# Reordering weight splitting across tables with dedicated part buffers, moving output stores to the scalar queue, and a shorter final combine

A Trainium2 kernel in raw Bass, reviewed for correctness before it was run.

## The reference

~~~python
import numpy as np
import jax
import jax.numpy as jnp
def _softmax(x, axis=-1):
    return jax.nn.softmax(x, axis=axis)
def _gelu(x):
    return jax.nn.gelu(x, approximate=True)
def _silu(x):
    return jax.nn.silu(x)
def _sigmoid(x):
    return jax.nn.sigmoid(x)
def _layernorm(x, axis=-1, eps=1e-05):
    m = jnp.mean(x, axis=axis, keepdims=True)
    v = jnp.var(x, axis=axis, keepdims=True)
    return (x - m) / jnp.sqrt(v + eps)
def _scatter_add(tgt, idx, src, axis=0):
    return tgt.at[idx].add(src)
def _segment_sum(src, seg, n):
    return jax.ops.segment_sum(src, seg, n)
kernel_name = 'mk_rec_standalone_d1_rec_r8_ec5f32'
def setup_inputs(seed: int=0):
    np.random.seed(seed)
    _w = jnp.asarray
    def _rec_inputs():
        import jax
        import jax.numpy as jnp
        _rk = jax.random.key(seed)
        r_x0 = jax.random.bernoulli(jax.random.fold_in(_rk, 1), 1e-05, (1024, 12500)).astype(jnp.float32)
        r_x1 = jax.random.bernoulli(jax.random.fold_in(_rk, 2), 2e-05, (1024, 6250)).astype(jnp.float32)
        r_x2 = jax.random.bernoulli(jax.random.fold_in(_rk, 3), 5e-05, (1024, 2500)).astype(jnp.float32)
        r_x3 = jax.random.bernoulli(jax.random.fold_in(_rk, 4), 0.0001, (1024, 1250)).astype(jnp.float32)
        r_x4 = jax.random.bernoulli(jax.random.fold_in(_rk, 5), 0.0002, (1024, 625)).astype(jnp.float32)
        r_x5 = jax.random.bernoulli(jax.random.fold_in(_rk, 6), 0.0005, (1024, 250)).astype(jnp.float32)
        r_x6 = jax.random.bernoulli(jax.random.fold_in(_rk, 7), 0.001, (1024, 1000)).astype(jnp.float32)
        r_x7 = jax.random.bernoulli(jax.random.fold_in(_rk, 8), 0.002, (1024, 500)).astype(jnp.float32)
        r_x8 = jax.random.bernoulli(jax.random.fold_in(_rk, 9), 0.005, (1024, 200)).astype(jnp.float32)
        r_x9 = jax.random.bernoulli(jax.random.fold_in(_rk, 10), 0.01, (1024, 100)).astype(jnp.float32)
        return (r_x0, r_x1, r_x2, r_x3, r_x4, r_x5, r_x6, r_x7, r_x8, r_x9)
    r_x0, r_x1, r_x2, r_x3, r_x4, r_x5, r_x6, r_x7, r_x8, r_x9 = _rec_inputs()
    def _L0_rec_setup():
        import jax, jax.numpy as jnp
        import numpy as np
        VOCABS = [12500, 6250, 2500, 1250, 625, 250, 1000, 500, 200, 100]
        BATCH = 1024
        EMB_DIM = 64
        key = jax.random.key(seed)
        inp = {}
        for i, v in enumerate(VOCABS):
            key, k_idx, k_w = jax.random.split(key, 3)
            idx = jax.random.randint(k_idx, (BATCH,), 0, v)
            inp[f'x{i}'] = jax.nn.one_hot(idx, v, dtype=jnp.float32)
            inp[f'w{i}'] = jax.random.normal(k_w, (v, EMB_DIM), dtype=jnp.float32) * 0.05
        return inp
    _L0_rec_all = _L0_rec_setup()
    _L0_rec_in = {k: v for k, v in _L0_rec_all.items() if k in ('w0', 'w1', 'w2', 'w3', 'w4', 'w5', 'w6', 'w7', 'w8', 'w9')}
    del _L0_rec_all
    return {'r_x0': r_x0, 'r_x1': r_x1, 'r_x2': r_x2, 'r_x3': r_x3, 'r_x4': r_x4, 'r_x5': r_x5, 'r_x6': r_x6, 'r_x7': r_x7, 'r_x8': r_x8, 'r_x9': r_x9, 'L0_rec_w0': _L0_rec_in['w0'], 'L0_rec_w1': _L0_rec_in['w1'], 'L0_rec_w2': _L0_rec_in['w2'], 'L0_rec_w3': _L0_rec_in['w3'], 'L0_rec_w4': _L0_rec_in['w4'], 'L0_rec_w5': _L0_rec_in['w5'], 'L0_rec_w6': _L0_rec_in['w6'], 'L0_rec_w7': _L0_rec_in['w7'], 'L0_rec_w8': _L0_rec_in['w8'], 'L0_rec_w9': _L0_rec_in['w9']}
def reference(r_x0, r_x1, r_x2, r_x3, r_x4, r_x5, r_x6, r_x7, r_x8, r_x9, L0_rec_w0, L0_rec_w1, L0_rec_w2, L0_rec_w3, L0_rec_w4, L0_rec_w5, L0_rec_w6, L0_rec_w7, L0_rec_w8, L0_rec_w9):
    import jax
    import jax.numpy as jnp
    def _L0_rec_ref(x0, x1, x2, x3, x4, x5, x6, x7, x8, x9, w0, w1, w2, w3, w4, w5, w6, w7, w8, w9):
        import jax, jax.numpy as jnp
        import numpy as np
        VOCABS = [12500, 6250, 2500, 1250, 625, 250, 1000, 500, 200, 100]
        BATCH = 1024
        EMB_DIM = 64
        xs = [x0, x1, x2, x3, x4, x5, x6, x7, x8, x9]
        ws = [w0, w1, w2, w3, w4, w5, w6, w7, w8, w9]
        embs = [jnp.dot(x, w) for x, w in zip(xs, ws)]
        emb_sum = embs[0]
        q_emb = jnp.dot(xs[0] ** 2, ws[0] ** 2)
        for i in range(1, len(xs)):
            emb_sum = emb_sum + embs[i]
            q_emb = q_emb + jnp.dot(xs[i] ** 2, ws[i] ** 2)
        fm_ans = 0.5 * (emb_sum ** 2 - q_emb)
        return jnp.concatenate([fm_ans] + embs, axis=-1)
    y = _L0_rec_ref(r_x0, r_x1, r_x2, r_x3, r_x4, r_x5, r_x6, r_x7, r_x8, r_x9, L0_rec_w0, L0_rec_w1, L0_rec_w2, L0_rec_w3, L0_rec_w4, L0_rec_w5, L0_rec_w6, L0_rec_w7, L0_rec_w8, L0_rec_w9)
    return y
_drawn_inputs = setup_inputs
def setup_inputs(seed=0):
    import zlib
    import numpy as np
    out = dict(_drawn_inputs(seed))
    spreads = {}
    factors = {}
    for name, (base, spread) in spreads.items():
        noise = np.random.default_rng([zlib.crc32(name.encode()), seed]).standard_normal(out[name].shape)
        drawn = base * np.exp(spread * noise) if base else spread * noise
        out[name] = jnp.asarray(drawn.astype(out[name].dtype))
    for name, factor in factors.items():
        out[name] = (out[name] * factor).astype(out[name].dtype)
    return out
~~~

## The kernel before

This version passed the check below.

~~~python
from contextlib import ExitStack
import concourse.bass as bass
from concourse import mybir
ALU = mybir.AluOpType
ACT = mybir.ActivationFunctionType
F32 = mybir.dt.float32
BF16 = mybir.dt.bfloat16
I32 = mybir.dt.int32
P = 128
D = 64
BATCH = 1024
NB = BATCH // P
PARTS = 6
PD = PARTS * D
VOCABS = [12500, 6250, 2500, 1250, 625, 250, 1000, 500, 200, 100]
NT = len(VOCABS)
TILES = [-(-v // P) for v in VOCABS]
ORDER = [
    (8, [[1, 1]]),
    (6, [[4, 4]]),
    (7, [[2, 2]]),
    (0, [[4, 3]] * 14),
    (4, [[3, 2]]),
    (1, [[4, 3]] * 7),
    (9, [[1]]),
    (2, [[2, 2]] * 5),
    (5, [[2]]),
    (3, [[4, 2], [3, 1]]),
]
SLOTS = 4
CHUNK = 4
GROUP = 8
NGROUPS = sum(len(groups) for _, groups in ORDER)
NCHUNKS = sum(len(g) for _, groups in ORDER for g in groups)
class Group:
    def __init__(self, table, index, chunk, tile, sizes):
        self.table, self.index, self.chunk, self.tile, self.sizes = table, index, chunk, tile, sizes
        self.tiles = sum(sizes)
        self.last = False
def plan():
    tables, index, chunk = [], 0, 0
    for table, sizes in ORDER:
        groups, tile = [], 0
        for s in sizes:
            groups.append(Group(table, index, chunk, tile, s))
            index, chunk, tile = index + 1, chunk + len(s), tile + sum(s)
        assert tile == TILES[table]
        groups[-1].last = True
        pairs = (len(groups) - 2) // 2
        looped = pairs > 1 and all(len(s) * 2 == SLOTS and s == sizes[0] for s in sizes)
        n = 2 * pairs if looped else 0
        tables.append((table, groups[0], groups[1:3] if looped else [], pairs if looped else 0,
                       groups[1 + n:], groups[-1]))
    return tables
def groups_in_order():
    index = chunk = 0
    for table, sizes in ORDER:
        for s in sizes:
            yield Group(table, index, chunk, 0, s)
            index, chunk = index + 1, chunk + len(s)
def rec_kernel(nc, xs, ws, out):
    tables = plan()
    chunks_before = [g.chunk for g in groups_in_order()]
    w_first = {}
    total = 0
    for t, _ in ORDER:
        w_first[t] = total
        total += TILES[t]
    x_dram = [x.rearrange("(p t) b -> p (t b)", p=P) for x in xs]
    w_dram = [w.rearrange("(p t) d -> p (t d)", p=P) for w in ws]
    with ExitStack() as ctx:
        def sb(name, shape, dt):
            return ctx.enter_context(nc.sbuf_tensor(name, shape, dt))
        def sem(name):
            return ctx.enter_context(nc.semaphore(name))
        sums = ctx.enter_context(nc.psum_tensor("sums", [P, NB, 512], F32))
        w_all = sb("w_all", [P, total * D], F32)
        x_ring = [sb(f"x_ring{s}", [P, CHUNK * BATCH], F32) for s in range(SLOTS)]
        parts = [sb(f"parts{i}", [P, GROUP, PD], BF16) for i in range(2)]
        w_now = sb("w_now", [P, GROUP, D], F32)
        w_rest = sb("w_rest", [P, GROUP, D], F32)
        w_square = sb("w_square", [P, GROUP, D], F32)
        q_rest = sb("q_rest", [P, GROUP, D], F32)
        differs = [sb(f"differs{i}", [P, CHUNK * BATCH], BF16) for i in range(2)]
        odd_counts = sb("odd_counts", [P, NCHUNKS], F32)
        odd_total = sb("odd_total", [P, 1], F32)
        odd_flag = sb("odd_flag", [1, 1], I32)
        ones = sb("ones", [P, 1], F32)
        zeros = sb("zeros", [P, P], BF16)
        stage = sb("stage", [P, NB, PD], F32)
        low_sum = sb("low_sum", [P, NB, D], F32)
        emb_sum = sb("emb_sum", [P, NB, D], F32)
        q_sum = sb("q_sum", [P, NB, 3 * D], F32)
        out_sb = sb("out_sb", [P, NT + 1, NB, D], F32)
        w_landed = [sem(f"w_landed{t}") for t in range(NT)]
        x_landed = [sem(f"x_landed{s}") for s in range(SLOTS)]
        x_multiplied = sem("x_multiplied")
        x_checked = sem("x_checked")
        w_copied = sem("w_copied")
        w_high = sem("w_high")
        w_middle = sem("w_middle")
        w_rested = sem("w_rested")
        squared = sem("squared")
        q_high = sem("q_high")
        q_middle = sem("q_middle")
        q_rested = sem("q_rested")
        w_low = sem("w_low")
        parts_ready = sem("parts_ready")
        constants = sem("constants")
        bank_summed = sem("bank_summed")
        even_copied = sem("even_copied")
        odd_copied = sem("odd_copied")
        combined = sem("combined")
        table_out = sem("table_out")
        stage_used = sem("stage_used")
        odd_ready = sem("odd_ready")
        odd_summed = sem("odd_summed")
        flag_ready = sem("flag_ready")
        stored = sem("stored")
        gx_landed = sem("gx_landed")
        gx_ready = sem("gx_ready")
        g_multiplied = sem("g_multiplied")
        g_added = sem("g_added")
        g_chain = sem("g_chain")
        g_done = sem("g_done")
        block = ctx.enter_context(nc.Block())
        def run(eng, table, step, between=None):
            _, head, pair, pairs, rest, _ = table
            step(head, 0, head.chunk, head.index)
            if between:
                between()
            if pairs:
                with eng.Fori(0, pairs) as i:
                    for group in pair:
                        step(group, i, group.chunk + SLOTS * i, group.index + 2 * i)
            for group in rest:
                step(group, 0, group.chunk, group.index)
        def wait_whole(eng, n, b):
            if b < NB - 1:
                eng.wait_ge(bank_summed, (NB - 1) * n + b + 1)
            else:
                last = tables[n][5]
                eng.wait_ge(x_multiplied, last.chunk + len(last.sizes))
        def w_tiles(group, i):
            at = (w_first[group.table] + group.tile + 2 * group.tiles * i) * D
            return w_all[:, bass.ds(at, group.tiles * D)].rearrange("p (t d) -> p t d", d=D)
        @block.sync
        def _(sp):
            def load(group, i, k, g):
                at = group.tile + 2 * group.tiles * i
                for c, n in enumerate(group.sizes):
                    slot = (group.chunk + c) % SLOTS
                    if group.chunk + c >= SLOTS:
                        sp.wait_ge(x_multiplied, k + (c + 1 - SLOTS))
                        sp.wait_ge(x_checked, k + (c + 1 - SLOTS))
                    sp.dma_start(x_ring[slot][:, 0:n * BATCH],
                                 x_dram[group.table][:, bass.ds(at * BATCH, n * BATCH)]
                                 ).then_inc(x_landed[slot], 16)
                    at = at + n
            for table in tables:
                run(sp, table, load)
            for n, (t, _) in enumerate(ORDER):
                sp.wait_ge(table_out, n + 1)
                sp.dma_start(out[t + 1], out_sb[:, t + 1, :, :]).then_inc(stored, 16)
            sp.wait_ge(table_out, NT + 1)
            sp.dma_start(out[0], out_sb[:, 0, :, :]).then_inc(stored, 16)
            sp.wait_ge(stored, 16 * (NT + 1))
            sp.wait_ge(flag_ready, 1)
            odd = sp.value_load(odd_flag[0:1, 0:1], min_val=0, max_val=1)
            with sp.If(odd != 0):
                for n, (t, _) in enumerate(ORDER):
                    base = w_first[t]
                    with sp.Fori(0, TILES[t]) as i:
                        sp.wait_ge(g_multiplied, base + i + 1)
                        sp.dma_start(x_ring[0][:, 0:BATCH],
                                     x_dram[t][:, bass.ds(i * BATCH, BATCH)]).then_inc(gx_landed, 16)
                sp.wait_ge(g_done, 1)
                for t in range(NT + 1):
                    sp.dma_start(out[t], out_sb[:, t, :, :]).then_inc(stored, 16)
                sp.wait_ge(stored, 2 * 16 * (NT + 1))
        @block.scalar
        def _(act):
            for t, _ in ORDER:
                act.dma_start(w_all[:, w_first[t] * D:(w_first[t] + TILES[t]) * D],
                              w_dram[t]).then_inc(w_landed[t], 16)
            def split(group, i, k, g):
                part = parts[group.index % 2][:, 0:group.tiles, :]
                if group.index >= 2:
                    act.wait_ge(x_multiplied, k - (group.chunk - chunks_before[group.index - 1]))
                act.wait_ge(w_copied, g + 1)
                nc.scalar.activation(part[:, :, 0:D], w_now[:, 0:group.tiles, :], ACT.Copy).then_inc(w_high, 1)
                act.wait_ge(squared, g + 1)
                nc.scalar.activation(part[:, :, 3 * D:4 * D], w_square[:, 0:group.tiles, :],
                                     ACT.Copy).then_inc(q_high, 1)
                act.wait_ge(w_rested, g + 1)
                nc.scalar.activation(part[:, :, D:2 * D], w_rest[:, 0:group.tiles, :],
                                     ACT.Copy).then_inc(w_middle, 1)
                act.wait_ge(q_rested, g + 1)
                nc.scalar.activation(part[:, :, 4 * D:5 * D], q_rest[:, 0:group.tiles, :],
                                     ACT.Copy).then_inc(q_middle, 1)
            def to_stage(n):
                if n:
                    act.wait_ge(stage_used, n)
                for b in range(0, NB, 2):
                    wait_whole(act, n, b)
                    nc.scalar.activation(stage[:, b, :], sums[:, b, 0:PD], ACT.Copy
                                         ).then_inc(even_copied, 1)
            for n, table in enumerate(tables):
                run(act, table, split, (lambda m=n - 1: to_stage(m)) if n else None)
            to_stage(NT - 1)
        @block.gpsimd
        def _(pool):
            def split(group, i, k, g):
                part = parts[group.index % 2][:, 0:group.tiles, :]
                w = w_now[:, 0:group.tiles, :]
                rest, square = w_rest[:, 0:group.tiles, :], w_square[:, 0:group.tiles, :]
                qrest = q_rest[:, 0:group.tiles, :]
                if group.index:
                    pool.wait_ge(parts_ready, g)
                pool.wait_ge(w_landed[group.table], 16)
                nc.gpsimd.tensor_copy(w, w_tiles(group, i)).then_inc(w_copied, 1)
                pool.wait_ge(w_copied, g + 1)
                nc.gpsimd.tensor_tensor(square, w, w, ALU.mult).then_inc(squared, 1)
                pool.wait_ge(w_high, g + 1)
                nc.gpsimd.tensor_tensor(rest, w, part[:, :, 0:D], ALU.subtract).then_inc(w_rested, 1)
                pool.wait_ge(q_high, g + 1)
                nc.gpsimd.tensor_tensor(qrest, square, part[:, :, 3 * D:4 * D], ALU.subtract
                                        ).then_inc(q_rested, 1)
                pool.wait_ge(w_middle, g + 1)
                nc.gpsimd.tensor_tensor(part[:, :, 2 * D:3 * D], rest, part[:, :, D:2 * D],
                                        ALU.subtract).then_inc(w_low, 1)
                pool.wait_ge(q_middle, g + 1)
                nc.gpsimd.tensor_tensor(part[:, :, 5 * D:6 * D], qrest, part[:, :, 4 * D:5 * D],
                                        ALU.subtract).then_inc(parts_ready, 1)
            for table in tables:
                run(pool, table, split)
        @block.tensor
        def _(pe):
            def multiply(group, i, k, g):
                part = parts[group.index % 2]
                pe.wait_ge(w_low, g + 1)
                pe.wait_ge(parts_ready, g + 1)
                tile = 0
                for c, n in enumerate(group.sizes):
                    slot = (group.chunk + c) % SLOTS
                    pe.wait_ge(x_landed[slot], 16 * ((group.chunk + c) // SLOTS + 1 + i))
                    x = x_ring[slot][:, :].bitcast(BF16).rearrange("p (t b h) -> p t b h", h=2, b=BATCH)
                    for t in range(n):
                        tile += 1
                        whole = group.last and tile == group.tiles
                        for b in range(NB):
                            last = nc.tensor.matmul(sums[:, b, 0:PD], x[:, t, b * P:(b + 1) * P, 1],
                                                    part[:, tile - 1, :], start=False, stop=False,
                                                    skip_group_check=True)
                            if whole and b < NB - 1:
                                last.then_inc(bank_summed, 1)
                    last.then_inc(x_multiplied, 1)
            pe.wait_ge(constants, 1)
            for n, table in enumerate(tables):
                for b in range(NB):
                    if n:
                        pe.wait_ge(odd_copied if b % 2 else even_copied,
                                   NB // 2 * (n - 1) + b // 2 + 1)
                    nc.tensor.matmul(sums[:, b, PD:PD + 1], zeros[:, :], zeros[:, 0:1],
                                     start=True, stop=True, skip_group_check=True)
                run(pe, table, multiply)
            pe.wait_ge(constants, 2)
            pe.wait_ge(even_copied, NB // 2 * NT)
            pe.wait_ge(odd_ready, 1)
            nc.tensor.matmul(sums[0:1, 0, PD:PD + 1], odd_total[:, :], ones[:, :], start=True,
                             stop=True, skip_group_check=True).then_inc(odd_summed, 1)
            pe.wait_ge(flag_ready, 1)
            odd = pe.value_load(odd_flag[0:1, 0:1], min_val=0, max_val=1)
            with pe.If(odd != 0):
                w_tile, wq_tile = w_rest[:, 0, :], w_square[:, 0, :]
                for t, _ in ORDER:
                    base = w_first[t]
                    with pe.Fori(0, TILES[t]) as i:
                        pe.wait_ge(gx_landed, 16 * (base + i + 1))
                        pe.wait_ge(gx_ready, base + i + 1)
                        for b in range(NB):
                            nc.tensor.matmul(sums[:, b, 0:D], x_ring[0][:, b * P:(b + 1) * P],
                                             w_tile, start=True, stop=True, skip_group_check=True)
                            last = nc.tensor.matmul(sums[:, b, D:2 * D], x_ring[1][:, b * P:(b + 1) * P],
                                                    wq_tile, start=False, stop=True,
                                                    skip_group_check=True)
                        last.then_inc(g_multiplied, 1)
        @block.vector
        def _(dve):
            nc.vector.memset(zeros[:, :], 0.0).then_inc(constants, 1)
            nc.vector.memset(ones[:, :], 1.0).then_inc(constants, 1)
            nc.vector.memset(emb_sum[:, :, :], 0.0).then_inc(constants, 1)
            nc.vector.memset(q_sum[:, :, :], 0.0).then_inc(constants, 1)
            def check(group, i, k, g):
                for c, n in enumerate(group.sizes):
                    slot = (group.chunk + c) % SLOTS
                    dve.wait_ge(x_landed[slot], 16 * ((group.chunk + c) // SLOTS + 1 + i))
                    if group.chunk + c >= 2:
                        dve.wait_ge(x_checked, k + c - 1)
                    x = x_ring[slot][:, 0:n * BATCH]
                    nc.vector.scalar_tensor_tensor(out=differs[(group.chunk + c) % 2][:, 0:n * BATCH], in0=x, scalar=0.0,
                                                   in1=x, op0=ALU.is_gt, op1=ALU.not_equal,
                                                   accum_out=odd_counts[:, bass.ds(k + c, 1)]
                                                   ).then_inc(x_checked, 1)
            chain = [0]
            def link(ins, done):
                ins.then_inc(done, 1)
                chain[0] += 1
                dve.wait_ge(done, chain[0])
            def to_stage(n):
                for b in range(1, NB, 2):
                    wait_whole(dve, n, b)
                    nc.vector.tensor_copy(stage[:, b, :], sums[:, b, 0:PD]).then_inc(odd_copied, 1)
            def combine(n):
                t = ORDER[n][0]
                emb = out_sb[:, t + 1, :, :]
                if n == 0:
                    dve.wait_ge(constants, 4)
                dve.wait_ge(even_copied, NB // 2 * (n + 1))
                dve.wait_ge(odd_copied, NB // 2 * (n + 1))
                link(nc.vector.tensor_tensor(low_sum[:, :, :], stage[:, :, D:2 * D],
                                             stage[:, :, 2 * D:3 * D], ALU.add), combined)
                link(nc.vector.tensor_tensor(emb, low_sum[:, :, :], stage[:, :, 0:D], ALU.add), combined)
                link(nc.vector.tensor_tensor(q_sum[:, :, :], q_sum[:, :, :], stage[:, :, 3 * D:6 * D],
                                             ALU.add), combined)
                nc.vector.tensor_tensor(emb_sum[:, :, :], emb_sum[:, :, :], emb, ALU.add
                                        ).then_inc(stage_used, 1)
                dve.wait_ge(stage_used, n + 1)
                nc.vector.nop().then_inc(table_out, 1)
            for n, table in enumerate(tables):
                run(dve, table, check, (lambda m=n - 1: combine(m)) if n else None)
                to_stage(n)
            dve.wait_ge(x_checked, NCHUNKS)
            nc.vector.tensor_reduce(odd_total[:, :], odd_counts[:, :], mybir.AxisListType.X,
                                    ALU.add).then_inc(odd_ready, 1)
            combine(NT - 1)
            fm = out_sb[:, 0, :, :]
            link(nc.vector.tensor_tensor(low_sum[:, :, :], q_sum[:, :, D:2 * D],
                                         q_sum[:, :, 2 * D:3 * D], ALU.add), combined)
            link(nc.vector.tensor_tensor(low_sum[:, :, :], low_sum[:, :, :], q_sum[:, :, 0:D],
                                         ALU.add), combined)
            link(nc.vector.tensor_tensor(fm, emb_sum[:, :, :], emb_sum[:, :, :], ALU.mult), combined)
            link(nc.vector.tensor_tensor(fm, fm, low_sum[:, :, :], ALU.subtract), combined)
            nc.vector.tensor_scalar(fm, fm, 0.5, None, ALU.mult).then_inc(table_out, 1)
            dve.wait_ge(odd_summed, 1)
            nc.vector.tensor_scalar(odd_flag[0:1, 0:1], sums[0:1, 0, PD:PD + 1], 1.0, None,
                                    ALU.min).then_inc(flag_ready, 1)
            dve.wait_ge(flag_ready, 1)
            odd = dve.value_load(odd_flag[0:1, 0:1], min_val=0, max_val=1)
            with dve.If(odd != 0):
                steps = [0]
                def g_link(ins):
                    ins.then_inc(g_chain, 1)
                    steps[0] += 1
                    dve.wait_ge(g_chain, steps[0])
                q = q_sum[:, :, 0:D]
                dve.wait_ge(stored, 16 * (NT + 1))
                dve.wait_ge(x_multiplied, NCHUNKS)
                dve.wait_ge(parts_ready, NGROUPS)
                nc.vector.nop().then_inc(g_multiplied, 1)
                g_link(nc.vector.memset(q_sum[:, :, :], 0.0))
                g_link(nc.vector.memset(emb_sum[:, :, :], 0.0))
                for t, _ in ORDER:
                    base = w_first[t]
                    emb = out_sb[:, t + 1, :, :]
                    g_link(nc.vector.memset(emb, 0.0))
                    with dve.Fori(0, TILES[t]) as i:
                        dve.wait_ge(gx_landed, 16 * (base + i + 1))
                        w = w_all[:, bass.ds((base + i) * D, D)]
                        nc.vector.tensor_tensor(x_ring[1][:, 0:BATCH], x_ring[0][:, 0:BATCH],
                                                x_ring[0][:, 0:BATCH], ALU.mult)
                        nc.vector.tensor_tensor(w_square[:, 0, :], w, w, ALU.mult)
                        nc.vector.tensor_copy(w_rest[:, 0, :], w).then_inc(gx_ready, 1)
                        dve.wait_ge(g_multiplied, base + i + 2)
                        nc.vector.tensor_tensor(emb, emb, sums[:, :, 0:D], ALU.add)
                        nc.vector.tensor_tensor(q, q, sums[:, :, D:2 * D], ALU.add).then_inc(g_added, 1)
                        dve.wait_ge(g_added, base + i + 1)
                    g_link(nc.vector.tensor_tensor(emb_sum[:, :, :], emb_sum[:, :, :], emb, ALU.add))
                g_link(nc.vector.tensor_tensor(fm, emb_sum[:, :, :], emb_sum[:, :, :], ALU.mult))
                g_link(nc.vector.tensor_tensor(fm, fm, q, ALU.subtract))
                nc.vector.tensor_scalar(fm, fm, 0.5, None, ALU.mult).then_inc(g_done, 1)
def kernel(**inputs):
    import numpy as _np
    import concourse.bacc as _bacc
    from concourse.bass_utils import run_bass_kernel_spmd as _run
    nc = _bacc.Bacc("TRN2", target_bir_lowering=False, num_devices=1)
    arrays, xs, ws = {}, [], []
    for i, tiles in enumerate(TILES):
        x, w = _np.asarray(inputs[f"r_x{i}"]), _np.asarray(inputs[f"L0_rec_w{i}"])
        pad = ((0, tiles * P - VOCABS[i]), (0, 0))
        for name, a, aps in ((f"in_x{i}_dram", x.T, xs), (f"in_w{i}_dram", w, ws)):
            a = _np.ascontiguousarray(_np.pad(a, pad))
            arrays[name] = a
            aps.append(nc.dram_tensor(name, a.shape, F32, kind="ExternalInput").ap())
    out = nc.dram_tensor("out_0_dram", (NT + 1, P, NB, D), F32, kind="ExternalOutput").ap()
    rec_kernel(nc, xs, ws, out)
    r = _run(nc, [arrays], core_ids=[0])
    got = r.results[0]["out_0_dram"]
    return _np.ascontiguousarray(got.transpose(2, 1, 0, 3).reshape(BATCH, (NT + 1) * D))
~~~

## The change

The change lets the scalar and GpSimd engines split weights ahead of the tensor engine. A STEPS list interleaves loads, head splits, remaining splits and PSUM evacuation, and every single-group table gets its own parts buffer, while tables 0, 1, 2 and 3 alternate between two shared ones. Table outputs are stored from the scalar queue as soon as they are combined. The last table is reduced straight from PSUM, with its q work divided over the scalar, GpSimd and vector engines, to shorten the tail.

~~~diff
--- before.py
+++ after.py
@@ -26,42 +26,65 @@
     (2, [[2, 2]] * 5),
     (5, [[2]]),
     (3, [[4, 2], [3, 1]]),
 ]
+STEPS = [
+    ("load", 8), ("load", 6), ("load", 7), ("load", 0), ("load", 4),
+    ("head", 8), ("head", 6), ("stage", 8), ("head", 7), ("stage", 6), ("head", 0), ("stage", 7),
+    ("load", 1), ("load", 9), ("head", 4), ("rest", 0), ("head", 1), ("stage", 0), ("stage", 4),
+    ("load", 2), ("load", 5), ("head", 9), ("rest", 1), ("head", 2), ("stage", 1), ("stage", 9),
+    ("load", 3), ("head", 5), ("rest", 2), ("head", 3), ("stage", 2), ("stage", 5), ("rest", 3),
+]
 SLOTS = 4
 CHUNK = 4
 GROUP = 8
 NGROUPS = sum(len(groups) for _, groups in ORDER)
 NCHUNKS = sum(len(g) for _, groups in ORDER for g in groups)
 class Group:
-    def __init__(self, table, index, chunk, tile, sizes):
-        self.table, self.index, self.chunk, self.tile, self.sizes = table, index, chunk, tile, sizes
+    def __init__(self, table, chunk, tile, sizes):
+        self.table, self.chunk, self.tile, self.sizes = table, chunk, tile, sizes
         self.tiles = sum(sizes)
         self.last = False
+        self.split = self.buffer = self.free_after = None
+class Table:
+    def __init__(self, table, sizes, chunk):
+        self.table, self.groups, tile = table, [], 0
+        for s in sizes:
+            self.groups.append(Group(table, chunk, tile, s))
+            chunk, tile = chunk + len(s), tile + sum(s)
+        assert tile == TILES[table]
+        self.groups[-1].last = True
+        self.end = chunk
+        pairs = (len(sizes) - 2) // 2
+        self.pairs = pairs if pairs > 1 else 0
+        if self.pairs:
+            assert all(2 * len(s) == SLOTS and s == sizes[0] for s in sizes)
+        self.looped = self.groups[1:3] if self.pairs else []
+        self.straight = self.groups[1 + 2 * self.pairs:]
 def plan():
-    tables, index, chunk = [], 0, 0
-    for table, sizes in ORDER:
-        groups, tile = [], 0
-        for s in sizes:
-            groups.append(Group(table, index, chunk, tile, s))
-            index, chunk, tile = index + 1, chunk + len(s), tile + sum(s)
-        assert tile == TILES[table]
-        groups[-1].last = True
-        pairs = (len(groups) - 2) // 2
-        looped = pairs > 1 and all(len(s) * 2 == SLOTS and s == sizes[0] for s in sizes)
-        n = 2 * pairs if looped else 0
-        tables.append((table, groups[0], groups[1:3] if looped else [], pairs if looped else 0,
-                       groups[1 + n:], groups[-1]))
+    tables, chunk = {}, 0
+    for t, sizes in ORDER:
+        tables[t] = Table(t, sizes, chunk)
+        chunk = tables[t].end
+    split, shared = 0, []
+    for step, t in STEPS:
+        if step not in ("head", "rest"):
+            continue
+        for group in tables[t].groups[:1] if step == "head" else tables[t].groups[1:]:
+            group.split, split = split, split + 1
+            if len(tables[t].groups) == 1:
+                group.buffer = f"parts_of_{t}"
+                continue
+            group.buffer = f"parts{len(shared) % 2}"
+            if len(shared) >= 2:
+                before = shared[-2]
+                group.free_after = before.chunk + len(before.sizes)
+                if group in tables[t].looped:
+                    group.free_after = group.chunk - len(group.sizes)
+            shared.append(group)
     return tables
-def groups_in_order():
-    index = chunk = 0
-    for table, sizes in ORDER:
-        for s in sizes:
-            yield Group(table, index, chunk, 0, s)
-            index, chunk = index + 1, chunk + len(s)
 def rec_kernel(nc, xs, ws, out):
     tables = plan()
-    chunks_before = [g.chunk for g in groups_in_order()]
     w_first = {}
     total = 0
     for t, _ in ORDER:
         w_first[t] = total
@@ -75,14 +98,18 @@
             return ctx.enter_context(nc.semaphore(name))
         sums = ctx.enter_context(nc.psum_tensor("sums", [P, NB, 512], F32))
         w_all = sb("w_all", [P, total * D], F32)
         x_ring = [sb(f"x_ring{s}", [P, CHUNK * BATCH], F32) for s in range(SLOTS)]
-        parts = [sb(f"parts{i}", [P, GROUP, PD], BF16) for i in range(2)]
+        parts = {f"parts{i}": sb(f"parts{i}", [P, GROUP - 1, PD], BF16) for i in range(2)}
+        for t, table in tables.items():
+            if len(table.groups) == 1:
+                name = table.groups[0].buffer
+                parts[name] = sb(name, [P, TILES[t], PD], BF16)
         w_now = sb("w_now", [P, GROUP, D], F32)
         w_rest = sb("w_rest", [P, GROUP, D], F32)
         w_square = sb("w_square", [P, GROUP, D], F32)
         q_rest = sb("q_rest", [P, GROUP, D], F32)
-        differs = [sb(f"differs{i}", [P, CHUNK * BATCH], BF16) for i in range(2)]
+        differs = [sb(f"differs{i}", [P, CHUNK * BATCH], mybir.dt.uint8) for i in range(2)]
         odd_counts = sb("odd_counts", [P, NCHUNKS], F32)
         odd_total = sb("odd_total", [P, 1], F32)
         odd_flag = sb("odd_flag", [1, 1], I32)
         ones = sb("ones", [P, 1], F32)
@@ -90,8 +117,10 @@
         stage = sb("stage", [P, NB, PD], F32)
         low_sum = sb("low_sum", [P, NB, D], F32)
         emb_sum = sb("emb_sum", [P, NB, D], F32)
         q_sum = sb("q_sum", [P, NB, 3 * D], F32)
+        q_total = sb("q_total", [P, NB, D], F32)
+        q_last = sb("q_last", [P, NB, D], F32)
         out_sb = sb("out_sb", [P, NT + 1, NB, D], F32)
         w_landed = [sem(f"w_landed{t}") for t in range(NT)]
         x_landed = [sem(f"x_landed{s}") for s in range(SLOTS)]
         x_multiplied = sem("x_multiplied")
@@ -110,9 +139,13 @@
         bank_summed = sem("bank_summed")
         even_copied = sem("even_copied")
         odd_copied = sem("odd_copied")
         combined = sem("combined")
-        table_out = sem("table_out")
+        fm_ready = sem("fm_ready")
+        last_emb = sem("last_emb")
+        last_q_copied = sem("last_q_copied")
+        last_q_summed = sem("last_q_summed")
+        q_chain = sem("q_chain")
         stage_used = sem("stage_used")
         odd_ready = sem("odd_ready")
         odd_summed = sem("odd_summed")
         flag_ready = sem("flag_ready")
@@ -123,25 +156,23 @@
         g_added = sem("g_added")
         g_chain = sem("g_chain")
         g_done = sem("g_done")
         block = ctx.enter_context(nc.Block())
-        def run(eng, table, step, between=None):
-            _, head, pair, pairs, rest, _ = table
-            step(head, 0, head.chunk, head.index)
-            if between:
-                between()
-            if pairs:
-                with eng.Fori(0, pairs) as i:
-                    for group in pair:
-                        step(group, i, group.chunk + SLOTS * i, group.index + 2 * i)
-            for group in rest:
-                step(group, 0, group.chunk, group.index)
+        def run_head(eng, table, step):
+            group = table.groups[0]
+            step(group, 0, group.chunk, group.split)
+        def run_rest(eng, table, step):
+            if table.pairs:
+                with eng.Fori(0, table.pairs) as i:
+                    for group in table.looped:
+                        step(group, i, group.chunk + SLOTS * i, group.split + 2 * i)
+            for group in table.straight:
+                step(group, 0, group.chunk, group.split)
         def wait_whole(eng, n, b):
             if b < NB - 1:
                 eng.wait_ge(bank_summed, (NB - 1) * n + b + 1)
             else:
-                last = tables[n][5]
-                eng.wait_ge(x_multiplied, last.chunk + len(last.sizes))
+                eng.wait_ge(x_multiplied, tables[ORDER[n][0]].end)
         def w_tiles(group, i):
             at = (w_first[group.table] + group.tile + 2 * group.tiles * i) * D
             return w_all[:, bass.ds(at, group.tiles * D)].rearrange("p (t d) -> p t d", d=D)
         @block.sync
@@ -156,18 +187,18 @@
                     sp.dma_start(x_ring[slot][:, 0:n * BATCH],
                                  x_dram[group.table][:, bass.ds(at * BATCH, n * BATCH)]
                                  ).then_inc(x_landed[slot], 16)
                     at = at + n
-            for table in tables:
-                run(sp, table, load)
-            for n, (t, _) in enumerate(ORDER):
-                sp.wait_ge(table_out, n + 1)
-                sp.dma_start(out[t + 1], out_sb[:, t + 1, :, :]).then_inc(stored, 16)
-            sp.wait_ge(table_out, NT + 1)
+            for t, _ in ORDER:
+                run_head(sp, tables[t], load)
+                run_rest(sp, tables[t], load)
+            sp.wait_ge(last_emb, 2)
+            sp.dma_start(out[ORDER[-1][0] + 1], out_sb[:, ORDER[-1][0] + 1, :, :]).then_inc(stored, 16)
+            sp.wait_ge(fm_ready, 1)
             sp.dma_start(out[0], out_sb[:, 0, :, :]).then_inc(stored, 16)
+            sp.wait_ge(flag_ready, 1)
+            odd = sp.value_load(odd_flag[0:1, 0:1], min_val=0, max_val=P * NCHUNKS * CHUNK * BATCH)
             sp.wait_ge(stored, 16 * (NT + 1))
-            sp.wait_ge(flag_ready, 1)
-            odd = sp.value_load(odd_flag[0:1, 0:1], min_val=0, max_val=1)
             with sp.If(odd != 0):
                 for n, (t, _) in enumerate(ORDER):
                     base = w_first[t]
                     with sp.Fori(0, TILES[t]) as i:
@@ -179,15 +210,15 @@
                     sp.dma_start(out[t], out_sb[:, t, :, :]).then_inc(stored, 16)
                 sp.wait_ge(stored, 2 * 16 * (NT + 1))
         @block.scalar
         def _(act):
-            for t, _ in ORDER:
+            def load(t):
                 act.dma_start(w_all[:, w_first[t] * D:(w_first[t] + TILES[t]) * D],
                               w_dram[t]).then_inc(w_landed[t], 16)
             def split(group, i, k, g):
-                part = parts[group.index % 2][:, 0:group.tiles, :]
-                if group.index >= 2:
-                    act.wait_ge(x_multiplied, k - (group.chunk - chunks_before[group.index - 1]))
+                part = parts[group.buffer][:, 0:group.tiles, :]
+                if group.free_after is not None:
+                    act.wait_ge(x_multiplied, k - (group.chunk - group.free_after))
                 act.wait_ge(w_copied, g + 1)
                 nc.scalar.activation(part[:, :, 0:D], w_now[:, 0:group.tiles, :], ACT.Copy).then_inc(w_high, 1)
                 act.wait_ge(squared, g + 1)
                 nc.scalar.activation(part[:, :, 3 * D:4 * D], w_square[:, 0:group.tiles, :],
@@ -200,23 +231,40 @@
                                      ACT.Copy).then_inc(q_middle, 1)
             def to_stage(n):
                 if n:
                     act.wait_ge(stage_used, n)
+                    t = ORDER[n - 1][0]
+                    act.dma_start(out[t + 1], out_sb[:, t + 1, :, :]).then_inc(stored, 16)
                 for b in range(0, NB, 2):
                     wait_whole(act, n, b)
                     nc.scalar.activation(stage[:, b, :], sums[:, b, 0:PD], ACT.Copy
                                          ).then_inc(even_copied, 1)
-            for n, table in enumerate(tables):
-                run(act, table, split, (lambda m=n - 1: to_stage(m)) if n else None)
-            to_stage(NT - 1)
+            for step, t in STEPS:
+                if step == "load":
+                    load(t)
+                elif step == "head":
+                    run_head(act, tables[t], split)
+                elif step == "rest":
+                    run_rest(act, tables[t], split)
+                else:
+                    to_stage([u for u, _ in ORDER].index(t))
+            act.wait_ge(stage_used, NT - 1)
+            t = ORDER[-2][0]
+            act.dma_start(out[t + 1], out_sb[:, t + 1, :, :]).then_inc(stored, 16)
+            wait_whole(act, NT - 1, NB - 1)
+            nc.scalar.activation(stage[:, NB // 2:, 3 * D:], sums[:, NB // 2:, 3 * D:PD], ACT.Copy
+                                 ).then_inc(last_q_copied, 1)
+            act.wait_ge(odd_summed, 1)
+            nc.scalar.activation(odd_flag[0:1, 0:1], sums[0:1, NB - 1, PD:PD + 1], ACT.Copy
+                                 ).then_inc(flag_ready, 1)
         @block.gpsimd
         def _(pool):
             def split(group, i, k, g):
-                part = parts[group.index % 2][:, 0:group.tiles, :]
+                part = parts[group.buffer][:, 0:group.tiles, :]
                 w = w_now[:, 0:group.tiles, :]
                 rest, square = w_rest[:, 0:group.tiles, :], w_square[:, 0:group.tiles, :]
                 qrest = q_rest[:, 0:group.tiles, :]
-                if group.index:
+                if group.split:
                     pool.wait_ge(parts_ready, g)
                 pool.wait_ge(w_landed[group.table], 16)
                 nc.gpsimd.tensor_copy(w, w_tiles(group, i)).then_inc(w_copied, 1)
                 pool.wait_ge(w_copied, g + 1)
@@ -231,14 +279,24 @@
                                         ALU.subtract).then_inc(w_low, 1)
                 pool.wait_ge(q_middle, g + 1)
                 nc.gpsimd.tensor_tensor(part[:, :, 5 * D:6 * D], qrest, part[:, :, 4 * D:5 * D],
                                         ALU.subtract).then_inc(parts_ready, 1)
-            for table in tables:
-                run(pool, table, split)
+            for step, t in STEPS:
+                if step == "head":
+                    run_head(pool, tables[t], split)
+                elif step == "rest":
+                    run_rest(pool, tables[t], split)
+            q = q_last[:, NB // 2:, :]
+            pool.wait_ge(last_q_copied, 1)
+            nc.gpsimd.tensor_tensor(q, stage[:, NB // 2:, 4 * D:5 * D], stage[:, NB // 2:, 5 * D:],
+                                    ALU.add).then_inc(q_chain, 1)
+            pool.wait_ge(q_chain, 1)
+            nc.gpsimd.tensor_tensor(q, q, stage[:, NB // 2:, 3 * D:4 * D], ALU.add
+                                    ).then_inc(last_q_summed, 1)
         @block.tensor
         def _(pe):
             def multiply(group, i, k, g):
-                part = parts[group.index % 2]
+                part = parts[group.buffer]
                 pe.wait_ge(w_low, g + 1)
                 pe.wait_ge(parts_ready, g + 1)
                 tile = 0
                 for c, n in enumerate(group.sizes):
@@ -255,23 +313,25 @@
                             if whole and b < NB - 1:
                                 last.then_inc(bank_summed, 1)
                     last.then_inc(x_multiplied, 1)
             pe.wait_ge(constants, 1)
-            for n, table in enumerate(tables):
+            for n, (t, _) in enumerate(ORDER):
                 for b in range(NB):
                     if n:
                         pe.wait_ge(odd_copied if b % 2 else even_copied,
                                    NB // 2 * (n - 1) + b // 2 + 1)
                     nc.tensor.matmul(sums[:, b, PD:PD + 1], zeros[:, :], zeros[:, 0:1],
                                      start=True, stop=True, skip_group_check=True)
-                run(pe, table, multiply)
+                run_head(pe, tables[t], multiply)
+                run_rest(pe, tables[t], multiply)
             pe.wait_ge(constants, 2)
-            pe.wait_ge(even_copied, NB // 2 * NT)
+            pe.wait_ge(last_q_copied, 1)
+            pe.wait_ge(last_emb, 2)
             pe.wait_ge(odd_ready, 1)
-            nc.tensor.matmul(sums[0:1, 0, PD:PD + 1], odd_total[:, :], ones[:, :], start=True,
+            nc.tensor.matmul(sums[0:1, NB - 1, PD:PD + 1], odd_total[:, :], ones[:, :], start=True,
                              stop=True, skip_group_check=True).then_inc(odd_summed, 1)
             pe.wait_ge(flag_ready, 1)
-            odd = pe.value_load(odd_flag[0:1, 0:1], min_val=0, max_val=1)
+            odd = pe.value_load(odd_flag[0:1, 0:1], min_val=0, max_val=P * NCHUNKS * CHUNK * BATCH)
             with pe.If(odd != 0):
                 w_tile, wq_tile = w_rest[:, 0, :], w_square[:, 0, :]
                 for t, _ in ORDER:
                     base = w_first[t]
@@ -325,29 +385,47 @@
                                              ALU.add), combined)
                 nc.vector.tensor_tensor(emb_sum[:, :, :], emb_sum[:, :, :], emb, ALU.add
                                         ).then_inc(stage_used, 1)
                 dve.wait_ge(stage_used, n + 1)
-                nc.vector.nop().then_inc(table_out, 1)
-            for n, table in enumerate(tables):
-                run(dve, table, check, (lambda m=n - 1: combine(m)) if n else None)
-                to_stage(n)
+            for n, (t, _) in enumerate(ORDER):
+                run_head(dve, tables[t], check)
+                if n:
+                    combine(n - 1)
+                if n == NT - 1:
+                    link(nc.vector.tensor_tensor(low_sum[:, :, :], q_sum[:, :, D:2 * D],
+                                                 q_sum[:, :, 2 * D:3 * D], ALU.add), combined)
+                    link(nc.vector.tensor_tensor(q_total[:, :, :], low_sum[:, :, :],
+                                                 q_sum[:, :, 0:D], ALU.add), combined)
+                run_rest(dve, tables[t], check)
+                if n < NT - 1:
+                    to_stage(n)
             dve.wait_ge(x_checked, NCHUNKS)
             nc.vector.tensor_reduce(odd_total[:, :], odd_counts[:, :], mybir.AxisListType.X,
                                     ALU.add).then_inc(odd_ready, 1)
-            combine(NT - 1)
+            emb = out_sb[:, ORDER[-1][0] + 1, :, :]
+            def over_parts(to, banks, first):
+                return nc.vector.tensor_reduce(
+                    to[:, banks, :], sums[:, banks, first:first + 3 * D].rearrange(
+                        "p b (k d) -> p b d k", k=3), mybir.AxisListType.X, ALU.add)
+            lower, upper = slice(0, NB // 2), slice(NB // 2, NB)
+            wait_whole(dve, NT - 1, NB // 2 - 1)
+            over_parts(emb, lower, 0).then_inc(last_emb, 1)
+            link(over_parts(q_last, lower, 3 * D), combined)
+            dve.wait_ge(last_q_copied, 1)
+            over_parts(emb, upper, 0).then_inc(last_emb, 1)
+            dve.wait_ge(last_emb, 2)
             fm = out_sb[:, 0, :, :]
-            link(nc.vector.tensor_tensor(low_sum[:, :, :], q_sum[:, :, D:2 * D],
-                                         q_sum[:, :, 2 * D:3 * D], ALU.add), combined)
-            link(nc.vector.tensor_tensor(low_sum[:, :, :], low_sum[:, :, :], q_sum[:, :, 0:D],
+            link(nc.vector.tensor_tensor(emb_sum[:, :, :], emb_sum[:, :, :], emb, ALU.add), combined)
+            link(nc.vector.scalar_tensor_tensor(out=fm, in0=emb_sum[:, :, :], scalar=0.5,
+                                                in1=emb_sum[:, :, :], op0=ALU.mult, op1=ALU.mult),
+                 combined)
+            dve.wait_ge(last_q_summed, 1)
+            link(nc.vector.tensor_tensor(q_total[:, :, :], q_total[:, :, :], q_last[:, :, :],
                                          ALU.add), combined)
-            link(nc.vector.tensor_tensor(fm, emb_sum[:, :, :], emb_sum[:, :, :], ALU.mult), combined)
-            link(nc.vector.tensor_tensor(fm, fm, low_sum[:, :, :], ALU.subtract), combined)
-            nc.vector.tensor_scalar(fm, fm, 0.5, None, ALU.mult).then_inc(table_out, 1)
-            dve.wait_ge(odd_summed, 1)
-            nc.vector.tensor_scalar(odd_flag[0:1, 0:1], sums[0:1, 0, PD:PD + 1], 1.0, None,
-                                    ALU.min).then_inc(flag_ready, 1)
+            nc.vector.scalar_tensor_tensor(out=fm, in0=q_total[:, :, :], scalar=-0.5, in1=fm,
+                                           op0=ALU.mult, op1=ALU.add).then_inc(fm_ready, 1)
             dve.wait_ge(flag_ready, 1)
-            odd = dve.value_load(odd_flag[0:1, 0:1], min_val=0, max_val=1)
+            odd = dve.value_load(odd_flag[0:1, 0:1], min_val=0, max_val=P * NCHUNKS * CHUNK * BATCH)
             with dve.If(odd != 0):
                 steps = [0]
                 def g_link(ins):
                     ins.then_inc(g_chain, 1)
~~~

## The check

The check is the build for the chip, then a run in the instruction-level simulator with its race detector on. The run must end, and the outputs must be finite and agree with the reference within bounds. The ways it can end:

A. it passes
B. a data race: two accesses to the same memory (SBUF, PSUM or DRAM) that nothing orders, a PSUM bank conflict among them
C. a semaphore race: a wait that different increments can meet, or an increment or clear that is not ordered with a wait and can change what the wait sees
D. deadlock or hang: instructions wait on each other for ever, whether the build finds the cycle, the simulator stops, or the run times out
E. NaN or inf turns up in an output or on the way
F. wrong values: finite, but they differ from the reference by more than the check allows
G. a read of memory that was never written or still holds another tile's data, or an access out of bounds
H. the build refuses the kernel: no space, an operand or instruction that the hardware rules do not allow, or a check of the builder such as low-precision accumulation
I. the chip stops the program with an error

## The review, before the run

**Parts buffers (least trusted).** ACT and GpSimd write `parts[group.buffer]`, and PE reads it. PE's read-after-write order is sound: `pe.wait_ge(parts_ready, g + 1)` uses the split index, and GpSimd increments in that same order. The reverse order, reuse after PE has read, rests only on `if group.free_after is not None: act.wait_ge(x_multiplied, ...)`.

`plan()` sets `free_after` only under `if len(shared) >= 2`. Heads 8, 6 and 7 are single-group tables and do not enter `shared`. Head 0 is shared index 0, and head 4 is again single. Table 0's `groups[1]` therefore arrives with `len(shared) == 1`, gets `parts1`, and keeps `free_after = None`.

That is right for its first use. But table 0 has 14 groups and `pairs = 6`, so `looped = groups[1:3]`. The same object stands for groups 1, 3, 5, 7, 9 and 11 inside the `Fori`. The looped formula `group.chunk - len(group.sizes)` sits inside the skipped branch, so no trip of this object waits.

With numbers: table 0 starts at chunk 6.
- Group 1 is chunks 8 and 9, and PE finishes reading `parts1` at `x_multiplied = 10`.
- Group 2 (chunk 10, `free_after` 8) makes ACT wait for 8, which means group 0 is done.
- Group 3 then writes `parts1` with no further wait on PE. It needs 10, and only 8 is known.

In general, trip i guarantees 8 + 4i where 10 + 4i is needed.

No other path closes the gap. GpSimd waits on its own `parts_ready` and on ACT's semaphores. Neither engine waits on `x_landed` or `x_checked` inside this loop, and each engine has its own `Fori` without a barrier.

Timing does not hide it. Group 1 is 56 matmuls of 384 columns, about 9 µs at 2.4 GHz. A GpSimd split is five two-input ops and one copy over 448 elements, roughly 5 to 6 µs. ACT can reach group 3 while PE still reads group 1. Overwritten parts could also give wrong sums, but the unordered write against PE's read is met first.

**Other reuse waits, safe.** Table 0 `groups[2]` waits 8 + 4i, and group 13 waits 30. Head 1 waits 32. Table 1's loop waits 36 + 4i and 38 + 4i. Head 2 waits 48, and table 3's second group waits 61. Each covers the previous reader.

**Deadlock.** ACT and GpSimd follow the same STEPS. Each `load` precedes its split. Stages run in ORDER, and `stage_used >= n` is met by `combine(n-1)` before it is needed. No cycle found.

**Stores.** ACT stores ORDER[0..8], and SP stores the last table and `out[0]`: 11 stores, matching `16 * (NT + 1)`. Each ACT store follows the `stage_used` that covers its `emb`.

**Final PSUM work.** DVE reads banks 0–3 after `bank_summed >= 67`, while PE may still write banks 4–7. ACT copies the upper q after `x_multiplied >= 66`, and DVE reads those banks only after `last_q_copied`. PE's flag matmul in bank 7 waits for both `last_q_copied` and `last_emb >= 2`. The Trainium skill's PSUM page asks for guarding by bank, and this does it.

**q_last and stage.** GpSimd owns the upper half and DVE the lower; `last_q_summed` orders the join. ACT rewrites `stage` after `stage_used >= 9`.

**Space.** About 210,200 bytes per partition, against roughly 212,992 usable (the skill's SBUF page gives 208 KiB). It is tight but fits, helped by uint8 `differs` and seven-tile shared buffers.

**Types and numerics.** The 0/1 check values fit uint8, and the count goes to fp32. The int32 flag bound fits. The final `0.5*s*s - 0.5*q` matches the reference. The new last-table sum order costs only fp32 rounding. `q_total` and `q_last` are fully written before use.

Chances: A 4%, B 88%, C 2%, D 1%, E 0.5%, F 2%, G 0.5%, H 2%, I 0%.

Forecast: B

## The result

The version failed with a data race.

~~~text
RaceCondition: Single-core race (core 0)
WRITE(parts1) without proper synchronization with prior op READ(parts1) which is PE instruction #208, but this WRITE is only synchronized with PE instructions through #200.
Prior Instruction I-1386 :  PE Matmult out=[dt.float32@sums_set+3584:[[4096, 128], [1, 384]]] in=[dt.bfloat16@parts1_set:[[2688, 128], [1, 384]], dt.bfloat16@x_ring0_set+1793:[[8192, 128], [2, 128]]] start_tensor_calc=False stop_tensor_calc=False tile_size=(128, 128) tile_position=(0, 0) 
Current Instruction I-518 : ACT Activation wait:S[w_copied]>=R[Activation_tmp_515] out=[dt.bfloat16@parts1_set:[[2688, 128], [384, 7], [1, 64]]] in=[dt.float32@w_now_set:[[512, 128], [1, 448]], 0, 1, 0] func=ActivationFunctionType.Copy  update:S[w_high]++1
~~~

## The repair

A later version passed the same check. Against the failing version:

~~~diff
--- before.py
+++ after.py
@@ -75,11 +75,10 @@
                 group.buffer = f"parts_of_{t}"
                 continue
             group.buffer = f"parts{len(shared) % 2}"
-            if len(shared) >= 2:
-                before = shared[-2]
-                group.free_after = before.chunk + len(before.sizes)
-                if group in tables[t].looped:
-                    group.free_after = group.chunk - len(group.sizes)
+            if group in tables[t].looped:
+                group.free_after = group.chunk - len(group.sizes)
+            elif len(shared) >= 2:
+                group.free_after = shared[-2].chunk + len(shared[-2].sizes)
             shared.append(group)
     return tables
 def rec_kernel(nc, xs, ws, out):
~~~

## Why

The fault is in `plan()`. The whole assignment of `free_after`, the looped formula included, sits under `if len(shared) >= 2:`. Only tables with several groups enter `shared`. Tables 8, 6, 7 and 4 now have buffers of their own, so table 0's head is shared entry 0 and its `groups[1]` is entry 1. When `groups[1]` is planned the list has length 1, so `free_after` stays `None`.

For a buffer's first user that would be correct. But `self.looped = self.groups[1:3]` makes this same object stand for groups 1, 3, 5, 7, 9 and 11 of the `Fori`. ACT's `if group.free_after is not None:` is decided when the program is built, so no trip of this group emits the wait. The version before had `if group.index >= 2:` over all groups. There table 0's head had index 3, so every looped group waited.

The numbers in the message fit a count of matmuls starting from 1. Before table 0's `groups[1]`, PE issues 8 zero matmuls for each of four tables, which is 32. It also issues 8 for each of 2 + 8 + 4 + 7 = 21 tiles, which is 168. The total is 200, the last matmul of group 0, after which `x_multiplied` is 8. On the first trip, matmuls 201 to 208 multiply tile 0 of group 1.

The named read agrees with #208. `x_ring0` is the slot of chunk 8, offset 1793 is batch column 896 (block 7), `sums` offset 3584 is bank 7, and `parts1` is read at its first tile.

The order of events is then as follows.
1. ACT splits group 1 into `parts1` with no wait on PE.
2. ACT reaches group 2, which waits for `x_multiplied` to be at least 10 - (10 - 8) = 8. This orders ACT after #200.
3. On the second trip ACT comes to group 3. It waits only for `w_copied`, which GpSimd increments without waiting for PE.
4. ACT's first `activation` writes `part[:, :, 0:D]` of `parts1`. It needed `x_multiplied` at 10, the end of group 1, and knows only 8.

The message shows that same activation: seven tiles of 64 columns, `w_now` as input, an update of `w_high`, and a wait value held in a register as in a loop.

The repair tests `if group in tables[t].looped:` first, outside the length condition. Table 0's `groups[1]` then gets `free_after` 8 - 2 = 6. Trip 0 waits for 6, which costs only a wait for tables 8, 6 and 7, already split and staged earlier in `STEPS`. Trip 1 waits for 12 - 2 = 10, and every later trip waits for the previous odd group.

This is a cure, not a silencing. PE raises `x_multiplied` on the last matmul of each chunk, so ACT is held until the reads are over. GpSimd's writes into the same part follow through `w_middle` and `q_middle`, which ACT raises after its wait.

The `elif` branch is the old straight-line rule without the local name `before`. For every other group, table 1's loop included, the values do not change.

The evidence does not settle why the checker names #208 and not #201 or a later read. It also does not show whether any sum came out wrong in the failing run, which stopped at the race.

## On a chip

The fault would be real on a chip: ACT could replace weight parts while PE still has tiles of the earlier group to read, giving wrong sums for table 0 and in the combined output. This rests on the code and on the Trainium skill's architecture overview, which says engines run independently and that unsynchronised access to the same memory is a real hazard. Whether the timing would make the two meet was not run on a chip.

## The review in hindsight

The review was right in letter and in mechanism. The deciding step was to evaluate `len(shared)` at table 0's `groups[1]` with the single-group tables left out, and then to notice that "The same object stands for groups 1, 3, 5, 7, 9 and 11 inside the `Fori`." Its numbers, "It needs 10, and only 8 is known", are the message's gap: #200 is where `x_multiplied` becomes 8, and #208 lies in group 1. It also looked for another ordering path, through GpSimd, `x_landed` and `x_checked`, and found none.

One sentence is loose. "trip i guarantees 8 + 4i where 10 + 4i is needed" mixes two trips: the guarantee comes from group 2 in trip i, while the need arises in trip i + 1. The conclusion does not change. The timing estimate was support only, since the missing edge was already shown by the waits.

## What to carry to other kernels

When one planned object is reused as the body of a hardware loop, work out its waits for the second trip as well as the first: "first user of the buffer, no wait needed" holds for trip 0 only. When a change takes some users out of a shared rotation, recompute which user now comes first and whether it is looped. For each reuse, compare the semaphore value the writer is known to have seen with the value at which the last reader is done.
